# A change to a kernel

A Trainium2 kernel in raw Bass. Each change is traced through the code before it is run; then its result is given, and at the end why.

## The inputs

From the reference program:

~~~python
kernel_name = 'mk_conv_attn_hybrid_d4_conv_nchw128_r4_6cc230'
~~~

The reference program's inputs, by name, type and shape:

~~~text
x: float32 [32, 32, 16, 16]
L0_conv_g: float32 [32]
L0_conv_w_qkv: float32 [384, 32]
L0_conv_mem_kv: float32 [2, 4, 32, 4]
L0_conv_w_out: float32 [32, 128]
L0_conv_b_out: float32 [32]
L1_conv_weight_comp: float32 [32, 169]
L1_conv_kpe: float32 [1, 1, 51, 51]
L2_attn_v_matrix: float32 [4, 8, 1, 32, 32]
L2_attn_q_matrix: float32 [4, 8, 1, 32, 32]
L2_ffn_router_w: float32 [32, 8]
L2_ffn_router_b: float32 [8]
L2_ffn_expert_w: float32 [8, 32, 32]
L2_ffn_expert_b: float32 [8, 32]
L3_attn_Wq: float32 [32, 32]
L3_attn_bq: float32 [32]
L3_attn_Wk: float32 [32, 32]
L3_attn_bk: float32 [32]
L3_attn_Wv: float32 [32, 32]
L3_attn_bv: float32 [32]
L3_attn_Wu: float32 [32, 64]
L3_attn_bu: float32 [64]
L3_attn_pos_w: float32 [1023]
L3_attn_ln_gamma: float32 [64]
L3_attn_ln_beta: float32 [64]
L3_attn_Wf: float32 [64, 32]
L3_attn_bf: float32 [32]
L3_ffn_ffn_w1: float32 [33, 19, 32, 128]
L3_ffn_ffn_b1: float32 [33, 19, 128]
L3_ffn_ffn_w2: float32 [33, 19, 128, 32]
L3_ffn_ffn_b2: float32 [33, 19, 32]
L3_ffn_wq: float32 [33, 19, 32, 32]
L3_ffn_wk: float32 [33, 19, 32, 32]
L3_ffn_wv: float32 [33, 19, 32, 32]
L3_ffn_wo: float32 [33, 19, 32, 32]
L3_ffn_attn_mask: bool [33, 19]
L3_ffn_ffn_mask: bool [33, 19]
~~~

## The kernel

This version passes the check below. Parts that the changes do not touch are left out, as marked.

~~~python
import concourse.bass as bass
import numpy as np
from concourse import mybir
from contextlib import ExitStack
F32 = mybir.dt.float32
BF16 = mybir.dt.bfloat16
I32 = mybir.dt.int32
ALU = mybir.AluOpType
ACT = mybir.ActivationFunctionType
AXX = mybir.AxisListType.X
B, C, H, W = 32, 32, 16, 16
N = H * W
J, G = 4, 8
S = N // 128
COLS = G * N
CH = 512
NCH = COLS // CH
HEADS, DH = 4, 32
MEM = 4
KS, CONV_P = 51, 13
R = H - 1
# ... lines 22 to 25 left out
E = 8
AH, AHD = 4, 8
NB, NOPS, HID = 33, 19, 128
# ... lines 29 to 33 left out
def token_norm(m, sem, name, parts, outs, eps, mean_w, gamma=None, ready=None):
# ... lines 35 to 44 left out
    ps = m.ps
# ... lines 46 to 99 left out
def instance_norm(nc, m, sem, name, src, dst, src_loaded, beside_sp, first_act=None, beside_pool=None, then_act=None):
# ... lines 101 to 103 left out
    inv = sem(name + "_inv")
# ... lines 105 to 123 left out
        def _(act):
            if first_act:
                first_act(act)
            act.wait_ge(moments, G)
            act.activation(m.std8[:, :], m.bag[:, 1:2 * G:2], ACT.Sqrt, bias=m.eps[:, 0:1]).then_inc(std, 1)
            if then_act:
                then_act(act)
        @block.sync
        def _(sp):
            beside_sp(sp)
        if beside_pool:
            @block.gpsimd
            def _(pool):
                beside_pool(pool)
def linear_attention(nc, m, sem):
    ps = m.ps
# ... lines 140 to 196 left out
    with nc.Block() as block:
        @block.tensor
        def _(pe):
# ... lines 200 to 210 left out
            def project(w):
                p, u = order[w]
                j, g = unit(u)
                rows = slice(32 * j, 32 * j + 32)
# ... lines 215 to 287 left out
        def _(dve):
# ... lines 289 to 315 left out
            def normalise(u):
                q = tile(qt, u).rearrange("p j (h d) -> p j h d", h=HEADS)
                st = slice(16 * u, 16 * u + 16)
                dve.wait_ge(qexp_done, u + 1)
                dve.tensor_reduce(by_head(m.qsum[:, st]), q, AXX, ALU.add).then_inc(qsum_ready, 1)
                dve.wait_ge(qsum_ready, u + 1)
                dve.reciprocal(m.qinv[:, st], m.qsum[:, st]).then_inc(qinv_ready, 1)
# ... lines 323 to 359 left out
        def _(act):
# ... lines 361 to 365 left out
            def copy_transposed(p, u):
                j, g = unit(u)
                b = j * G + g
                if p == 0:
                    act.wait_ge(kt_ready, u + 1)
                    act.activation(ekt[:, b:b + 2, :].rearrange("p b n -> p (b n)"), ps[:, 4 + u % 4, :],
                                   ACT.Copy).then_inc(kt_copied, 1)
                else:
                    act.wait_ge(qt_ready, u + 1)
                    act.activation(tile(qf, u), ps[:, 4 + u % 4, :].rearrange("p (j n) -> p j n", j=J),
                                   ACT.Copy).then_inc(qt_copied, 1)
# ... lines 377 to 401 left out
        def _(sp):
            sp.wait_ge(classes, CLASSES)
            sp.dma_start(m.scratch_w, m.wclass[:, :, :]).then_inc(m.classes_stored, 16)
            sp.wait_ge(m.classes_stored, 16)
            sp.wait_ge(qt_copied, UN)
            for half, dst in enumerate((m.bl, m.br)):
                for q in range(8):
                    src = bass.AP(tensor=m.scratch_w.tensor, offset=m.scratch_w.offset + (q + half) * (2 * R + 1),
                                  ap=[[1, W], [CLASSES * (2 * R + 1), C], [1, W]])
                    sp.dma_start(dst[16 * q:16 * q + 16, :, :], src).then_inc(m.loaded_classes, 16)
# ... lines 412 to 431 left out
def peripheral_convolution(nc, m, sem, d):
    ps = m.ps
    zt = m.tmpA
    T = m.big
    yt_ready = sem("cv_zt_ready")
    yt_copied = sem("cv_zt_copied")
    t_ready = sem("cv_t_ready")
    t_copied_a = sem("cv_t_copied_a")
    t_copied_v = sem("cv_t_copied_v")
    turned = sem("cv_turned")
# ... lines 442 to 504 left out
        def _(act):
            for q in range(NCH):
                act.wait_ge(yt_ready, q + 1)
                act.activation(zt[:, :].rearrange("p (s g x) -> p g s x", s=S, g=G)[:, 2 * q:2 * q + 2],
                               ps[:, q, :].rearrange("p (g s x) -> p g s x", g=2, s=S),
                               ACT.Copy).then_inc(yt_copied, 1)
            for w in range(0, NT, 2):
                y, s = divmod(w, S)
                act.wait_ge(t_ready, w + 1)
                act.activation(T[:, s, y, :], ps[:, w % 4, :], ACT.Copy).then_inc(t_copied_a, 1)
            for ci in range(C // 4):
                act.wait_ge(out_ready, ci + 1)
                act.activation(m.co[:, ci, :], ps[:, (4 + ci) % 8, 0:N],
                               ACT.Copy).then_inc(out_copied, 1)
# ... lines 519 to 533 left out
def linear_transformer(nc, m, sem):
    ps = m.ps
# ... lines 536 to 538 left out
    def pair(name):
        return [sem(f"lt_{name}_{hf}") for hf in HALVES]
# ... lines 541 to 546 left out
    m_ready = pair("m_ready")
# ... lines 548 to 559 left out
    def half(t, hf):
# ... lines 561 to 688 left out
def mixture_of_experts(nc, m, sem):
    ps = m.ps
# ... lines 691 to 694 left out
    exp_done = sem("me_exp_done")
# ... lines 696 to 709 left out
    with nc.Block() as block:
# ... lines 711 to 751 left out
        def _(sp):
            sp.wait_ge(norm.done, NCH)
            for j in range(J):
                for e in range(4):
                    sp.dma_start(m.zrep[32 * e:32 * e + 32, j, :], z[32 * j:32 * j + 32, :]).then_inc(repeated, 16)
        def add(dve, k):
# ... lines 758 to 761 left out
        def _(dve):
# ... lines 763 to 769 left out
            l, k, one, sel = (lots(t) for t in (m.lg, m.key, m.one1, m.sel2))
# ... lines 771 to 813 left out
        def _(act):
            norm.act(act)
            act.wait_ge(steps, 3)
            act.activation(m.elg[:, :], m.lg[:, :], ACT.Exp).then_inc(exp_done, 1)
            gt_ps = ps[:, 1:3, :].rearrange("p a n -> p (a n)").bitcast(BF16)
            for h in range(2):
                act.wait_ge(gt_ready, h + 1)
                act.activation(m.gt[:, h * 1024:(h + 1) * 1024], gt_ps[:, h * 1024:(h + 1) * 1024],
                               ACT.Copy).then_inc(gt_copied, 1)
        @block.gpsimd
        def _(pool):
            pool.memset(m.gparts[:, :, 3, :], 0.0).then_inc(parts_made, 1)
def squared_attention(nc, m, sem):
    ps = m.ps
    z = m.z
    vm = m.vm
    vtok = m.tmpA
# ... lines 831 to 834 left out
    split = sem("sa_split")
# ... lines 836 to 851 left out
    pv_ready = sem("sa_pv_ready")
    pv_copied = sem("sa_pv_copied")
    order = [(g, hp, j) for g in range(G) for hp in range(2) for j in range(J)]
    NU = len(order)
# ... lines 856 to 866 left out
    with nc.Block() as block:
        @block.sync
        def _(sp):
            sp.dma_start(m.selqk32[:, :], m.d_selqk).then_inc(sel_loaded, 16)
            for p in range(NPART):
                if p == 0:
                    sp.wait_ge(cast_done, 2 * NCH)
                else:
                    sp.wait_ge(split, NCH * 5 if p == 1 else NCH * 6)
                for j in range(J):
                    sp.dma_start(m.qkstack[32 * p:32 * p + 32, :, j, :],
                                 m.qkparts[32 * j:32 * j + 32, :, p, :]).then_inc(stacked, 16)
        @block.tensor
        def _(pe):
# ... lines 881 to 912 left out
            def scores(u):
# ... lines 914 to 920 left out
                for s in range(S):
                    for k in range(2):
                        rows = slice(64 * k, 64 * k + 64)
# ... lines 924 to 927 left out
            def values(u0):
# ... lines 929 to 932 left out
                for k in range(2):
                    for s in range(S):
                        for u in (u0, u0 + 1):
                            g, hp, j = order[u]
                            h = 2 * hp + k
                            at = 0 if s == 0 else N
# ... lines 939 to 1003 left out
        def _(act):
            norm.act(act)
            for x in range(2):
                for k in range(NCH):
                    c = slice(k * CH, (k + 1) * CH)
                    act.wait_ge(projected, NCH * x + k + 1)
                    act.activation(exact[x][:, c], ps[:, NCH * x + k, :], ACT.Silu,
                                   bias=m.bqk[:, x:x + 1]).then_inc(silu_done, 1)
# ... lines 1012 to 1034 left out
        def _(pool):
            pool.wait_ge(sel_loaded, 16)
            pool.tensor_copy(m.selqk[0:32 * NPART, :, :, :].rearrange("p x a b -> p (x a b)"),
                             m.selqk32[:, :]).then_inc(sel_made, 1)
            pool.wait_ge(v_done, NCH)
            pool.wait_ge(stacked, 16 * NPART * J)
            pool.tensor_tensor(vm[:, :, :, :], vtok[:, :].rearrange("p (t d) -> p t d", d=32).unsqueeze(2)
                               .broadcast_to([128, G * S * J, AH, 32]),
                               m.headmask[:, None, :, :].broadcast_to([128, G * S * J, AH, 32]),
                               ALU.mult).then_inc(v_masked, 1)
            for u in range(1, NU, 2):
                pool.wait_ge(causal_done, u + 1)
                pool.tensor_tensor(diagonal(u), diagonal(u), diagonal(u), ALU.mult).then_inc(diag_squared[1], 1)
    gamma = [(m.gam[:, i:i + 1], m.bet[:, i:i + 1]) for i in range(2)]
    norm = token_norm(m, sem, "sa_norm", [m.sa, m.pa], [m.sa, m.pa], EPS_A, m.blkmean64, gamma)
    u_ready = sem("sa_u_ready")
# ... lines 1051 to 1057 left out
    with nc.Block() as block:
# ... lines 1059 to 1075 left out
        def _(dve):
            norm.dve(dve)
            for w, (i, part) in enumerate(both):
                for k in range(NCH):
                    c = slice(k * CH, (k + 1) * CH)
                    dve.wait_ge(norm.shifted, 2 * k + i + 1)
                    dve.wait_ge(u_ready, NCH * w + k + 1)
                    dve.scalar_tensor_tensor(part[:, c], ps[:, 4 * i + k, :], m.bu[:, i:i + 1], part[:, c],
                                             ALU.add, ALU.mult).then_inc(gated, 1)
            for k in range(NCH):
                c = slice(k * CH, (k + 1) * CH)
                dve.tensor_tensor(m.x[:, c], m.x[:, c], z[:, c], ALU.add).then_inc(summed, 1)
            for k in range(NCH):
# ... lines 1089 to 1091 left out
                dve.tensor_tensor(m.x[:, c], m.x[:, c], m.tmpB[:, c], ALU.add).then_inc(summed, 1)
            last_norm.dve(dve)
        @block.scalar
        def _(act):
            norm.act(act)
            for k in range(NCH):
                act.wait_ge(f_ready, k + 1)
                act.activation(m.tmpB[:, k * CH:(k + 1) * CH], ps[:, k, :], ACT.Relu,
                               bias=m.bf[:, 0:1]).then_inc(relu_done, 1)
            last_norm.act(act)
# ... lines 1102 to 1111 stand in the diff
    dve_through = sem("rb_dve_through")
    cleared = sem("rb_cleared")
    probed = sem("rb_probed")
    loaded = sem("rb_loaded")
    NLOAD = 3
    up_loaded = sem("rb_up_loaded")
    mats_ready = sem("rb_mats_ready")
# ... lines 1119 to 1138 stand in the diff
    z2_ready = sem("rb_z2_ready")
# ... lines 1140 to 1148 stand in the diff
        eng.sem_clear(go_sem)
    def registers(eng, name):
        return [eng.alloc_register(f"{name}_{r}") for r in ("step", "op", "code")]
    with nc.Block() as block:
# ... lines 1153 to 1158 stand in the diff
                at = sp.snap(at, min_val=0, max_val=NB * NOPS - 1)
                def row(t):
                    return t[bass.ds(at, 1)]
                sp.dma_start(m.w1[:, :], row(m.d_w1).broadcast_to([J, C, HID])).then_inc(up_loaded, 16)
                sp.dma_start(m.wsm[:, :, :].rearrange("d k (j c) -> d k j c", j=J),
                             row(m.d_small)[0].rearrange("d (k c) -> d k c", k=4)[:, :, None, :]
                             .broadcast_to([C, 4, J, C])).then_inc(matrices, 16)
                sp.dma_start(m.w2f[:, :], row(m.d_w2)[0]).then_inc(loaded, 16)
                sp.dma_start(m.b1[:, :], row(m.d_b1)[0]).then_inc(loaded, 16)
                sp.dma_start(m.b2[:, :], row(m.d_b2).broadcast_to([J, C, 1])).then_inc(loaded, 16)
                state(sp, go["sp"], regs)
        @block.tensor
        def _(pe):
            regs = registers(pe, "pe")
            def probe():
# ... lines 1174 to 1185 stand in the diff
                                   start=True, stop=True)
                mm.then_inc(mats_ready, 1)
                pe.wait_ge(mats_masked, 2)
# ... lines 1189 to 1254 stand in the diff
                    k, j = divmod(w, J)
                    rows = slice(32 * j, 32 * j + 32)
                    if w >= 6:
                        pe.wait_ge(relu_a if w % 2 == 0 else relu_v, (w - 6) // 2 + 1)
                    pe.matmul(ps[:, w % 6, :], m.w1[rows, :], h[rows, k * CH:(k + 1) * CH],
                              start=True, stop=True).then_inc(z1_ready, 1)
                for w in range(J):
                    up(w)
                for k in range(NCH):
                    for w in range(J * (k + 1), min(J * (k + 2), J * NCH)):
                        up(w)
                    if k == 0:
                        pe.wait_ge(loaded, 16 * NLOAD)
                    if k >= 2:
                        pe.wait_ge(z2_copied, k - 1)
                    pe.wait_ge(relu_a, 2 * (k + 1))
                    pe.wait_ge(relu_v, 2 * (k + 1))
# ... lines 1272 to 1274 left out
                    mm.then_inc(z2_ready, 1)
                pe.wait_ge(z2_copied, NCH)
# ... lines 1277 to 1290 left out
        def _(act):
            regs = registers(act, "act")
            def clear(loads=False):
                act.sem_inc(settled, 1)
                act.wait_ge(probed, 1)
                act.wait_ge(dve_through, 1)
                if loads:
# ... lines 1298 to 1303 stand in the diff
            def attention():
# ... lines 1305 to 1334 stand in the diff
                               bias=m.b2[:, 0:1]).then_inc(z2_copied, 1)
            def feed_forward():
                act.wait_ge(loaded, 16 * NLOAD)
                for k in range(NCH):
                    for j in (0, 2):
                        w = J * k + j
                        act.wait_ge(z1_ready, w + 1)
                        if w >= 8:
                            act.wait_ge(z2_ready, (w - 8) // J + 1)
                        act.activation(m.z1[:, w % 8, :], ps[:, w % 6, :], ACT.Relu, bias=m.b1[:, 0:1]).then_inc(relu_a, 1)
# ... lines 1345 to 1347 left out
                act.wait_ge(z2_copied, NCH)
            clear()
            state(act, go["act"], regs)
            with act.While(lambda: act.snap(regs[0]) < NB):
                with act.If(act.snap(regs[2]) > 1):
                    attention()
                with act.Else():
                    act.nop()
                with act.If(act.snap(regs[2]) < 3):
                    feed_forward()
                with act.Else():
# ... lines 1359 to 1364 stand in the diff
            def choose():
                n = 0
                def step(ins):
                    nonlocal n
                    ins.then_inc(ctl, 1)
                    n += 1
                    dve.wait_ge(ctl, n)
                r, key, one, sc = ps[0:1, 0, 0:NOPS], m.ckey, m.cone, m.csc
                dve.sem_inc(dve_through, 1)
# ... lines 1374 to 1380 left out
                step(dve.tensor_tensor(m.cprod[:, :, :], m.codes[:, :, :],
                                       one[:, None, :].broadcast_to([1, NB + 1, NOPS]), ALU.mult))
                step(dve.tensor_reduce(m.code[:, :], m.cprod[:, :, :], AXX, ALU.add))
                step(dve.scalar_tensor_tensor(m.cand[:, :], m.code[:, :], 0.5, m.ahead[:, :], ALU.is_gt, ALU.mult))
                step(dve.tensor_reduce(sc[:, 2:3], m.cand[:, :], AXX, ALU.max))
                step(dve.scalar_tensor_tensor(m.cand[:, :], m.revstep[:, :], sc[:, 2:3], m.code[:, :],
                                              ALU.is_equal, ALU.mult))
                dve.tensor_reduce(sc[:, 3:4], m.cand[:, :], AXX, ALU.add).then_inc(ctl, 1)
                dve.tensor_scalar(m.lim[:, :], sc[:, 2:3], -1.0, None, ALU.add).then_inc(ctl, 1)
                dve.tensor_scalar(m.state[:, 0:1], sc[:, 2:3], -1.0, float(TOP), ALU.mult, ALU.add).then_inc(ctl, 1)
                dve.tensor_scalar(m.state[:, 1:2], sc[:, 1:2], -1.0, float(TOP), ALU.mult, ALU.add).then_inc(ctl, 1)
                dve.wait_ge(ctl, n + 1)
                dve.tensor_copy(m.state[:, 2:3], sc[:, 3:4]).then_inc(ctl, 1)
                dve.wait_ge(ctl, n + 5)
                dve.wait_ge(cleared, 1)
                for x in (probed, dve_through, cleared, ctl):
                    dve.sem_clear(x)
# ... lines 1398 to 1435 stand in the diff
                    for j in (1, 3):
                        w = J * k + j
                        dve.wait_ge(z1_ready, w + 1)
                        if w >= 8:
                            dve.wait_ge(z2_ready, (w - 8) // J + 1)
                        dve.tensor_scalar(m.z1[:, w % 8, :], ps[:, w % 6, :], m.b1[:, 0:1], 0.0, ALU.add,
                                          ALU.max).then_inc(relu_v, 1)
                dve.wait_ge(relu_v, 2 * NCH)
            choose()
            state(dve, go_dve, regs)
            with dve.While(lambda: dve.snap(regs[0]) < NB):
                with dve.If(dve.snap(regs[2]) > 1):
                    attention()
                with dve.Else():
                    dve.nop()
                with dve.If(dve.snap(regs[2]) < 3):
                    feed_forward()
                with dve.Else():
                    dve.nop()
                choose()
                state(dve, go_dve, regs)
    with nc.Block() as block:
        @block.vector
        def _(dve):
            for k in range(NCH):
                c = slice(k * CH, (k + 1) * CH)
                dve.tensor_tensor(m.x[:, c], m.x[:, c], h[:, c], ALU.add).then_inc(added, 1)
        @block.sync
        def _(sp):
            stored = sem("rb_stored")
            for k in range(NCH):
                sp.wait_ge(added, k + 1)
                sp.dma_start(m.d_out.rearrange("(g j) c n -> (j c) g n", j=J)[:, 2 * k:2 * k + 2, :],
                             m.x[:, k * CH:(k + 1) * CH].rearrange("p (g n) -> p g n", g=2)).then_inc(stored, 16)
            sp.wait_ge(stored, 16 * NCH)
def place(nc, m, ctx):
    def sb(name, shape, dt=F32):
        return ctx.enter_context(nc.sbuf_tensor(name, shape, dt))
    m.ps = ctx.enter_context(nc.psum_tensor("ps", [128, 8, CH], F32))
    R_ = sb("R", [128, 4 * B * N])
# ... lines 1476 to 1479 left out
    m.tmpA = sb("tmpA", [128, COLS])
    m.tmpB, m.rstd = Q_[:, 0:COLS], Q_[:, COLS:2 * COLS]
    def view(at, names, dims, dt=F32, base=R_):
        size = 1
        for d in dims:
            size *= d
        t = base[:, at:at + (size // 2 if dt == BF16 else size)]
        if dt != F32:
            t = t.bitcast(dt)
        if len(dims) == 1:
            return t
        letters = "abcde"[:len(dims)]
        kw = {letters[i]: dims[i] for i in range(1, len(dims))}
        return t.rearrange(f"p ({' '.join(letters)}) -> p {' '.join(letters)}", **kw)
# ... lines 1494 to 1500 left out
    at = 2 * r
# ... lines 1502 to 1510 left out
    at = 3 * r + COLS + 1024
# ... lines 1512 to 1514 left out
    at = 0
# ... lines 1516 to 1528 left out
    m.qkstack = view(3 * r, "", [2, J, COLS], BF16)
    m.selqk = view(COLS, "", [2, 2, 128], BF16, base=P_)
    m.selqk32 = view(COLS + 256, "", [2 * 2 * 128], base=P_)[0:96]
    m.att = view(3 * r, "", [8, 2, 3 * 128])
# ... lines 1533 to 1540 stand in the diff
        for dims in dims_of:
            out.append(view(at, "", dims, base=t))
            at += int(np.prod(dims))
        assert at == t.shape[1]
        return out
    m.early = sb("early", [128, EARLY])
# ... lines 1547 to 1557 left out
    m.identb = sb("identb", [128, 128], BF16)
# ... lines 1559 to 1561 left out
    m.ones32 = sb("ones32", [128, 32])
# ... lines 1563 to 1587 left out
    m.wsm = view(COLS + 12 * N + 6 * CH + 2 * N + 1280, "", [4, 128])[0:C]
    m.w1 = view(0, "", [HID], base=m.early)
    m.w2f = view(128, "", [C], base=m.early)
    m.b1 = sb("b1", [128, 1])
# ... lines 1592 to 1600 stand in the diff
    m.code = sb("code", [1, NB + 1])
    m.cand = sb("cand", [1, NB + 1])
    m.ahead = sb("ahead", [1, NB + 1])
    m.codes = view(COLS + 1024, "", [NB + 1, NOPS], base=P_)[0:1]
# ... lines 1605 to 1640 left out
def load_second(nc, m, sem, d):
# ... lines 1642 to 1648 left out
    left = sem("l2_left")
# ... lines 1650 to 1695 left out
def conv_attn_hybrid(nc, d):
    m = Mem()
    with ExitStack() as ctx:
        def stages(*runs, last=False):
            sems = []
            with ExitStack() as own:
                def sem(name):
                    sems.append(own.enter_context(nc.semaphore(name)))
                    return sems[-1]
                for run, *args in runs:
                    run(nc, m, sem, *args)
                if not last:
                    with nc.Block() as block:
                        @block.gpsimd
                        def _(pool):
                            for s in sems[0::4]:
                                pool.sem_clear(s)
                        @block.vector
                        def _(dve):
                            for s in sems[1::4]:
                                dve.sem_clear(s)
                        @block.scalar
                        def _(act):
                            for s in sems[2::4]:
                                act.sem_clear(s)
                        @block.tensor
                        def _(pe):
                            for s in sems[3::4]:
                                pe.sem_clear(s)
        place(nc, m, ctx)
# ... lines 1726 to 1732 stand in the diff
        m.classes_stored = ctx.enter_context(nc.semaphore("classes_stored"))
        m.loaded_kpe = ctx.enter_context(nc.semaphore("loaded_kpe"))
        stages((load_first, d), (linear_attention,), (load_second, d), (peripheral_convolution, d),
               (linear_transformer,))
        stages((mixture_of_experts,), (squared_attention,),
               (routed_blocks,), last=True)
def constants():
# ... lines 1740 to 1751 left out
    part, j, e = p // 32, p // E % J, p % E
# ... lines 1753 to 1757 left out
    b = np.arange(B)
    own = (p[:, None] // C == b[None, :] % J)[:, None, :] & (b[None, None, :] // J == np.arange(G)[None, :, None])
    out["gather"] = own.astype(f)
# ... lines 1761 to 1766 stand in the diff
        for h in range(AH):
            for term, part_of in enumerate(terms[x]):
                sel[part_of, h, :, x, h // 2, h % 2, term, :] = np.eye(AHD)
# ... lines 1770 to 1778 left out
def kernel(**inputs):
# ... lines 1780 to 1784 left out
    def tile(t):
        return np.tile(t, (J, 1))
# ... lines 1787 to 1791 left out
    def rows(t, n=128):
# ... lines 1793 to 1798 left out
    early = [c["exchange"], c["ol"], c["orr"], tile(a["L0_conv_w_qkv"].T), a["L0_conv_w_out"].T,
             a["L0_conv_mem_kv"][0].reshape(HEADS * DH, MEM),
             np.tile(a["L0_conv_mem_kv"][1].transpose(2, 0, 1).reshape(MEM, HEADS * DH), (B, 1)), c["memmask"],
             tile(a["L0_conv_g"].reshape(C, 1)), tile(a["L0_conv_b_out"].reshape(C, 1)),
             below(a["L1_conv_weight_comp"])]
    lasting = [c["ident"], c["blkone"], c["causal"], c["headmask"].reshape(128, -1), c["ident32"], c["rank"],
               c["jmask"], rows(a["L2_ffn_router_b"]), np.tile(eb, (128 // E, 1)), rows(a["L3_attn_bv"]),
# ... lines 1806 to 1812 left out
              for n in ("q_matrix", "v_matrix")]
    arrays = {
        "x": a["x"].reshape(B, C, N),
# ... lines 1816 to 1821 stand in the diff
                             + [tile(z_mats[1].transpose(1, 0, 2).reshape(32, -1))], axis=1),
        "ew4": ew.reshape(E // 4, 4 * C, C).transpose(1, 0, 2),
        "masks": np.stack([a[f + "attn_mask"], a[f + "ffn_mask"]]).astype(np.int32).reshape(1, 2, NB * NOPS),
# ... lines 1825 to 1840 left out
~~~

## The check

Each version is built for the chip and then run in the instruction-level simulator with its race detector on. The run must end, and the outputs must be finite and agree with the reference within bounds. A version can fail by a data race, a semaphore race, a deadlock, NaN or inf, wrong values, a read of memory that it has not written, or a refusal by the build. The simulator fills memory that was never written with NaN and refuses most reads of bytes that still belong to an earlier tile.

## Change 1, to the kernel above

~~~diff
--- before.py
+++ after.py
@@ -1102,10 +1102,10 @@
 def routed_blocks(nc, m, sem):
     ps = m.ps
     h = m.h
+    m_ps = ps[:, 7, 0:N // 2].bitcast(BF16)
     TOP = 64
-    ut, htok, y0 = m.tmpA, m.tmpB, m.sa
-    NU = 2 * G
-    go = {e: sem("rb_go_" + e) for e in ("sp", "pe", "act")}
+    ut, vtok = m.tmpA, m.tmpB
+    go = {e: sem("rb_go_" + e) for e in ("sp", "pe", "act", "pool")}
     go_dve = sem("rb_go_dve")
     settled = sem("rb_settled")
     matrices = sem("rb_matrices")
@@ -1119,20 +1119,24 @@
     mats_masked = sem("rb_mats_masked")
     u_ready = sem("rb_u_ready")
     u_copied = sem("rb_u_copied")
-    ht_ready = sem("rb_ht_ready")
-    ht_copied = sem("rb_ht_copied")
+    vt_ready = sem("rb_vt_ready")
+    vt_copied = sem("rb_vt_copied")
     s_ready = sem("rb_s_ready")
     max_done = sem("rb_max_done")
-    negated = sem("rb_negated")
+    parts = sem("rb_parts")
+    m_ready = sem("rb_m_ready")
+    m_copied = sem("rb_m_copied")
+    st_ready = sem("rb_st_ready")
     exp_done = sem("rb_exp_done")
-    t_ready = sem("rb_t_ready")
-    t_copied_a = sem("rb_t_copied_a")
-    t_copied_v = sem("rb_t_copied_v")
     pv_ready = sem("rb_pv_ready")
+    y_kept = sem("rb_y_kept")
+    sum_added = sem("rb_sum_added")
     inv_done = sem("rb_inv_done")
-    y0_done = sem("rb_y0_done")
-    y_ready = sem("rb_y_ready")
-    y_copied = sem("rb_y_copied")
+    bc_ready = sem("rb_bc_ready")
+    y_done = sem("rb_y_done")
+    tables = sem("rb_tables")
+    zeroed = sem("rb_zeroed")
+    pool_through = sem("rb_pool_through")
     z1_ready = sem("rb_z1_ready")
     relu_a = sem("rb_relu_a")
     relu_v = sem("rb_relu_v")
@@ -1140,9 +1144,15 @@
     z2_copied = sem("rb_z2_copied")
     ctl = sem("rb_ctl")
     added = sem("rb_added")
-    per_block = [loaded, up_loaded, matrices, mats_ready, mats_masked, u_ready, u_copied, ht_ready, ht_copied, s_ready, max_done, negated,
-                 exp_done, t_ready, t_copied_a, t_copied_v, pv_ready, inv_done, y0_done, y_ready, y_copied,
-                 z1_ready, relu_a, relu_v, z2_ready, z2_copied]
+    per_block = [loaded, up_loaded, matrices, mats_ready, mats_masked, u_ready, u_copied, vt_ready, vt_copied,
+                 s_ready, max_done, parts, m_ready, m_copied, st_ready, exp_done, pv_ready, y_kept, sum_added,
+                 inv_done, bc_ready, y_done, pool_through, z1_ready, relu_a, relu_v, z2_ready, z2_copied]
+    def rows_of(j):
+        return slice(32 * j, 32 * j + 32)
+    def pair(h):
+        return (2, 3) if h == 0 else (0, 1)
+    def scored(g, h):
+        return 2 * g + h + 1
     def state(eng, go_sem, regs):
         eng.wait_ge(go_sem, 1)
         eng.reg_load(regs, m.state[0:1, 0:3])
@@ -1153,6 +1163,7 @@
         @block.sync
         def _(sp):
             regs = registers(sp, "sp")
+            sp.dma_start(m.atab[:, :], m.d_atab).then_inc(tables, 16)
             state(sp, go["sp"], regs)
             with sp.While(lambda: sp.snap(regs[0]) < NB):
                 at = sp.snap(regs[0], min_val=0, max_val=NB - 1) * NOPS + sp.snap(regs[1], min_val=0, max_val=NOPS - 1)
@@ -1174,12 +1185,66 @@
                 pe.wait_ge(settled, 1)
                 pe.transpose(ps[0:1, 0, 0:C], h[0:C, 0:1], m.ident[0:C, 0:C]).then_inc(probed, 1)
                 pe.sem_clear(settled)
+            def scores(g, j, half):
+                cols = slice(g * N, (g + 1) * N)
+                at = g * N + half * 128
+                return pe.matmul(ps[:, j, half * N:(half + 1) * N], ut[rows_of(j), at:at + 128], h[rows_of(j), cols],
+                                 start=True, stop=True)
+            def shift(g, j):
+                return pe.matmul(ps[:, 4 + j % 2, :].rearrange("p (t n) -> p t n", t=S), m.sel[rows_of(j), g, :],
+                                 m.mrow[rows_of(j), g % 2, None, :].broadcast_to([32, S, N]),
+                                 start=True, stop=False)
+            def turned(g, j, t):
+                at = g * N + t * 128
+                return pe.matmul(ps[:, 4 + j % 2, t * N:(t + 1) * N], h[rows_of(j), at:at + 128],
+                                 ut[rows_of(j), g * N:(g + 1) * N], start=False, stop=(t == S - 1))
+            def pair_scores(g, h_):
+                for half in range(S):
+                    for j in pair(h_):
+                        mm = scores(g, j, half)
+                mm.then_inc(s_ready, 1)
+            def maxima(g):
+                pe.wait_ge(parts, 4 * (g + 1))
+                for s in range(S):
+                    mm = pe.transpose(m_ps[:, s * 128:(s + 1) * 128],
+                                      m.parts[:, g % 2, s, :, :].rearrange("p j r -> p (j r)"), m.identb[:, :])
+                mm.then_inc(m_ready, 1)
+            def pair_turned(g, i):
+                a, b = 2 * i, 2 * i + 1
+                if i == 0:
+                    pe.wait_ge(m_copied, g + 1)
+                if 2 * g + i > 0:
+                    pe.wait_ge(exp_done, 2 * g + i)
+                shift(g, a)
+                shift(g, b)
+                ahead = g + 2 < G
+                if ahead:
+                    pe.wait_ge(max_done, scored(g + 1, i))
+                for t in range(S):
+                    if ahead:
+                        for j in pair(i):
+                            mm = scores(g + 2, j, t)
+                        if t == S - 1:
+                            mm.then_inc(s_ready, 1)
+                    turned(g, a, t)
+                    mm = turned(g, b, t)
+                mm.then_inc(st_ready, 1)
+            def values(g):
+                pe.wait_ge(exp_done, 2 * (g + 1))
+                if g >= 1:
+                    pe.wait_ge(y_kept, g)
+                for t in range(S):
+                    for j in range(J):
+                        at = (2 * g + t) * 128 + 32 * j
+                        pe.matmul(ps[rows_of(j), 6, 0:N], vtok[:, at:at + 32],
+                                  m.et[:, g % 2, j, t * N:(t + 1) * N], start=(t == 0), stop=(t == S - 1))
+            def sums(g):
+                for t in range(S):
+                    for j in range(J):
+                        mm = pe.matmul(ps[rows_of(j), 6, N:2 * N], m.oneg[:, g, :],
+                                       m.et[:, g % 2, j, t * N:(t + 1) * N], start=(t == 0), stop=(t == S - 1))
+                mm.then_inc(pv_ready, 1)
             def attention():
-                for q in range(NCH):
-                    for i in range(4):
-                        t = 4 * q + i
-                        mm = pe.transpose(ps[:, q, i * 128:(i + 1) * 128], h[:, t * 128:(t + 1) * 128], m.ident[:, :])
-                    mm.then_inc(ht_ready, 1)
                 pe.wait_ge(matrices, 16)
                 for i, (a, b) in enumerate(((0, 1), (2, 3))):
                     mm = pe.matmul(ps[:, 6 + i, 0:128], m.wsm[:, a, :], m.wsm[:, b, :],
@@ -1189,66 +1254,40 @@
                 for k in range(NCH):
                     pe.matmul(ps[:, 4 + k, :], m.sabd[:, :], h[:, k * CH:(k + 1) * CH],
                               start=True, stop=True).then_inc(u_ready, 1)
-                def scores(u):
-                    g, jp = divmod(u, 2)
-                    if u == 0:
-                        pe.wait_ge(ht_copied, NCH)
-                    if u % 4 == 0:
-                        pe.wait_ge(u_copied, u // 4 + 1)
-                    if u >= 2:
-                        pe.wait_ge(exp_done, 4 * (u - 1))
-                    for s in range(S):
-                        for i in range(2):
-                            rows = slice(32 * (2 * jp + i), 32 * (2 * jp + i) + 32)
-                            mm = pe.matmul(ps[:, 2 * (u % 2) + i, s * N:(s + 1) * N],
-                                           ut[rows, g * N + s * 128:g * N + (s + 1) * 128],
-                                           h[rows, g * N:(g + 1) * N], start=True, stop=True)
-                    mm.then_inc(s_ready, 1)
-                def transposes(u):
-                    pe.wait_ge(exp_done, 4 * (u + 1))
-                    if u == 0:
-                        pe.wait_ge(u_copied, NCH)
-                    if u >= 1:
-                        pe.wait_ge(t_copied_a, u)
-                        pe.wait_ge(t_copied_v, u)
-                    for i in range(2):
-                        for s in range(S):
-                            for ms in range(S):
-                                at = (2 * i + s) * N + ms * 128
-                                mm = pe.transpose(ps[:, 4 + i, ms * N + s * 128:ms * N + s * 128 + 128],
-                                                  m.ex[:, u % 2, at:at + 128], m.ident[:, :])
-                    mm.then_inc(t_ready, 1)
-                def values(u):
-                    g, jp = divmod(u, 2)
-                    if jp == 0 and g >= 2:
-                        pe.wait_ge(y0_done, g - 1)
-                    pe.wait_ge(t_copied_a, u + 1)
-                    pe.wait_ge(t_copied_v, u + 1)
-                    for part in range(2):
-                        for s in range(S):
-                            t = 2 * g + s
-                            for i in range(2):
-                                j = 2 * jp + i
-                                rows = slice(32 * j, 32 * j + 32)
-                                lhsT = htok[:, t * 128 + 32 * j:t * 128 + 32 * j + 32] if part == 0 else m.ones32[:, :]
-                                mm = pe.matmul(ps[rows, 6 + g % 2, part * N:(part + 1) * N], lhsT,
-                                               m.ext[:, u % 2, (2 * i + s) * N:(2 * i + s + 1) * N],
-                                               start=(s == 0), stop=(s == S - 1))
-                    mm.then_inc(pv_ready, 1)
-                scores(0)
-                scores(1)
-                for u in range(NU):
-                    transposes(u)
-                    if u + 2 < NU:
-                        scores(u + 2)
-                    if u >= 1:
-                        values(u - 1)
-                values(NU - 1)
-                for k in range(NCH):
-                    pe.wait_ge(y0_done, 2 * (k + 1))
-                    pe.matmul(ps[:, k, :], m.vobd[:, :], y0[:, k * CH:(k + 1) * CH],
-                              start=True, stop=True).then_inc(y_ready, 1)
-                pe.wait_ge(y_copied, NCH)
+                pe.wait_ge(u_copied, 1)
+                pair_scores(0, 0)
+                pair_scores(0, 1)
+                for q in range(NCH):
+                    pe.wait_ge(u_copied, q + 1)
+                    for i in range(4):
+                        t = 4 * q + i
+                        mm = pe.matmul(ps[:, 4 + q, i * 128:(i + 1) * 128], h[:, t * 128:(t + 1) * 128], m.vobd[:, :],
+                                       start=True, stop=True)
+                    mm.then_inc(vt_ready, 1)
+                for i in range(2):
+                    pe.wait_ge(max_done, scored(0, i))
+                    pair_scores(1, i)
+                pe.wait_ge(vt_copied, NCH)
+                pe.wait_ge(tables, 16)
+                maxima(0)
+                for g in range(G):
+                    pair_turned(g, 0)
+                    if g >= 1:
+                        values(g - 1)
+                    if g + 1 < G:
+                        maxima(g + 1)
+                    pair_turned(g, 1)
+                    if g >= 1:
+                        sums(g - 1)
+                values(G - 1)
+                sums(G - 1)
+                pe.wait_ge(inv_done, 1)
+                for g in range(G):
+                    mm = pe.matmul(ps[:, g // 2, (g % 2) * N:(g % 2) * N + N], m.bcast[:, g, :], m.inv[:, :],
+                                   start=True, stop=True)
+                    if g % 2:
+                        mm.then_inc(bc_ready, 1)
+                pe.wait_ge(y_done, NCH)
             def feed_forward():
                 pe.wait_ge(up_loaded, 16)
                 def up(w):
@@ -1298,6 +1337,7 @@
                     act.wait_ge(matrices, 16)
                     act.wait_ge(up_loaded, 16)
                     act.wait_ge(loaded, 16 * NLOAD)
+                    act.wait_ge(pool_through, 1)
                 for x in per_block:
                     act.sem_clear(x)
                 act.sem_inc(cleared, 1)
@@ -1305,30 +1345,22 @@
                 for k in range(NCH):
                     act.wait_ge(u_ready, k + 1)
                     act.activation(ut[:, k * CH:(k + 1) * CH], ps[:, 4 + k, :], ACT.Copy).then_inc(u_copied, 1)
-                def copy_transposed(u):
-                    act.wait_ge(t_ready, u + 1)
-                    if u >= 2:
-                        act.wait_ge(pv_ready, u - 1)
-                    act.activation(m.ext[:, u % 2, 0:2 * N], ps[:, 4, :], ACT.Copy).then_inc(t_copied_a, 1)
-                    if u % 2:
-                        act.activation(m.ext[:, u % 2, 2 * N:4 * N], ps[:, 5, :], ACT.Copy).then_inc(t_copied_v, 1)
-                for u in range(NU):
-                    act.wait_ge(negated, u + 1)
-                    if u >= 2:
-                        act.wait_ge(t_ready, u - 1)
+                for k in range(NCH):
+                    act.wait_ge(vt_ready, k + 1)
+                    act.activation(vtok[:, k * CH:(k + 1) * CH], ps[:, 4 + k, :], ACT.Copy).then_inc(vt_copied, 1)
+                def keep(g):
+                    act.wait_ge(pv_ready, g + 1)
+                    act.activation(m.yz[:, g, :], ps[:, 6, :], ACT.Copy).then_inc(y_kept, 1)
+                for g in range(G):
                     for i in range(2):
-                        for s in range(S):
-                            q = 2 * i + s
-                            act.activation(m.ex[:, u % 2, q * N:(q + 1) * N],
-                                           ps[:, 2 * (u % 2) + i, s * N:(s + 1) * N], ACT.Exp,
-                                           bias=m.negmx[:, u, q:q + 1]).then_inc(exp_done, 1)
-                    if u >= 1:
-                        copy_transposed(u - 1)
-                copy_transposed(NU - 1)
-                for k in range(NCH):
-                    act.wait_ge(y_ready, k + 1)
-                    act.activation(h[:, k * CH:(k + 1) * CH], ps[:, k, :], ACT.Copy).then_inc(y_copied, 1)
-                act.wait_ge(y_copied, NCH)
+                        act.wait_ge(st_ready, 2 * g + i + 1)
+                        if g >= 2 and i == 0:
+                            act.wait_ge(pv_ready, g - 1)
+                        act.activation(m.et[:, g % 2, 2 * i:2 * i + 2, :], ps[:, 4:6, :], ACT.Exp).then_inc(exp_done, 1)
+                    if g >= 1:
+                        keep(g - 1)
+                keep(G - 1)
+                act.wait_ge(y_done, NCH)
             def down(k):
                 act.wait_ge(z2_ready, k + 1)
                 act.activation(h[:, k * CH:(k + 1) * CH], ps[:, 6 + k % 2, :], ACT.Identity,
@@ -1359,6 +1391,46 @@
                     act.nop()
                 clear(loads=True)
                 state(act, go["act"], regs)
+        @block.gpsimd
+        def _(pool):
+            regs = registers(pool, "pool")
+            pool.memset(m.parts[:, :, :, :, :], 0.0).then_inc(zeroed, 1)
+            pool.wait_ge(zeroed, 1)
+            def split(g):
+                mx = m.mx[:, g, :].rearrange("p (j s) -> p s j", s=S)
+                part = [m.parts[:, g % 2, :, :, 3 * g + i] for i in range(3)]
+                pool.wait_ge(max_done, scored(g, 1))
+                if g >= 2:
+                    pool.wait_ge(m_ready, g - 1)
+                pool.tensor_copy(part[0], mx).then_inc(parts, 1)
+                pool.wait_ge(parts, 4 * g + 1)
+                pool.tensor_tensor(m.left[:, :, :], mx, part[0], ALU.subtract).then_inc(parts, 1)
+                pool.wait_ge(parts, 4 * g + 2)
+                pool.tensor_copy(part[1], m.left[:, :, :]).then_inc(parts, 1)
+                pool.wait_ge(parts, 4 * g + 3)
+                pool.tensor_tensor(part[2], m.left[:, :, :], part[1], ALU.subtract).then_inc(parts, 1)
+            def add_sums(g):
+                pool.wait_ge(y_kept, g + 1)
+                if g == 0:
+                    pool.tensor_copy(m.acc[:, :], m.yz[:, 0, N:2 * N]).then_inc(sum_added, 1)
+                else:
+                    pool.wait_ge(sum_added, g)
+                    pool.tensor_tensor(m.acc[:, :], m.acc[:, :], m.yz[:, g, N:2 * N], ALU.add).then_inc(sum_added, 1)
+            def attention():
+                for g in range(G):
+                    split(g)
+                    if g >= 3:
+                        add_sums(g - 3)
+                for g in range(G - 3, G):
+                    add_sums(g)
+            state(pool, go["pool"], regs)
+            with pool.While(lambda: pool.snap(regs[0]) < NB):
+                with pool.If(pool.snap(regs[2]) > 1):
+                    attention()
+                with pool.Else():
+                    pool.nop()
+                pool.sem_inc(pool_through, 1)
+                state(pool, go["pool"], regs)
         @block.vector
         def _(dve):
             regs = registers(dve, "dve")
@@ -1398,38 +1470,37 @@
                 for x in list(go.values()) + [go_dve]:
                     dve.sem_inc(x, 1)
             def attention():
-                for q in range(NCH):
-                    dve.wait_ge(ht_ready, q + 1)
-                    dve.tensor_copy(htok[:, q * CH:(q + 1) * CH], ps[:, q, :]).then_inc(ht_copied, 1)
                 dve.wait_ge(mats_ready, 1)
                 dve.scalar_tensor_tensor(m.sabd[:, :], ps[:, 6, 0:128], float(C) ** -0.5, m.blkone[:, :],
                                          ALU.mult, ALU.mult).then_inc(mats_masked, 1)
                 dve.tensor_tensor(m.vobd[:, :], ps[:, 7, 0:128], m.blkone[:, :], ALU.mult).then_inc(mats_masked, 1)
-                def copy_transposed(u):
-                    dve.wait_ge(t_ready, u + 1)
-                    if u >= 2:
-                        dve.wait_ge(pv_ready, u - 1)
-                    dve.tensor_copy(m.ext[:, u % 2, 2 * N:4 * N], ps[:, 5, :]).then_inc(t_copied_v, 1)
-                def normalise(g):
-                    dve.wait_ge(pv_ready, 2 * (g + 1))
-                    dve.reciprocal(m.rd[:, g % 2, :], ps[:, 6 + g % 2, N:2 * N]).then_inc(inv_done, 1)
-                    dve.wait_ge(inv_done, g + 1)
-                    dve.tensor_tensor(y0[:, g * N:(g + 1) * N], ps[:, 6 + g % 2, 0:N], m.rd[:, g % 2, :],
-                                      ALU.mult).then_inc(y0_done, 1)
-                for u in range(NU):
-                    dve.wait_ge(s_ready, u + 1)
-                    b = 2 * (u % 2)
-                    dve.tensor_reduce(m.mx[:, u, :], ps[:, b:b + 2, :].rearrange("p i (s m) -> p (i s) m", s=S),
+                def maximum(g, h_):
+                    a = pair(h_)[0]
+                    dve.wait_ge(s_ready, scored(g, h_))
+                    dve.tensor_reduce(m.mx[:, g, 2 * a:2 * a + 4], ps[:, a:a + 2, :].rearrange("p i (s m) -> p (i s) m", s=S),
                                       AXX, ALU.max).then_inc(max_done, 1)
-                    dve.wait_ge(max_done, u + 1)
-                    dve.tensor_scalar(m.negmx[:, u, :], m.mx[:, u, :], -1.0, None, ALU.mult).then_inc(negated, 1)
-                    if u % 2:
-                        copy_transposed(u - 1)
-                    if u >= 4 and u % 2 == 0:
-                        normalise((u - 4) // 2)
-                normalise(G - 2)
-                normalise(G - 1)
-                dve.wait_ge(y0_done, G)
+                def copy_maxima(g):
+                    dve.wait_ge(m_ready, g + 1)
+                    dve.tensor_copy(m.mrow[:, g % 2, :], m_ps).then_inc(m_copied, 1)
+                for g in range(2):
+                    for i in range(2):
+                        maximum(g, i)
+                copy_maxima(0)
+                for g in range(G):
+                    if g + 2 < G:
+                        maximum(g + 2, 0)
+                    if g + 1 < G:
+                        copy_maxima(g + 1)
+                    if g + 2 < G:
+                        maximum(g + 2, 1)
+                dve.wait_ge(sum_added, G)
+                dve.reciprocal(m.inv[:, :], m.acc[:, :]).then_inc(inv_done, 1)
+                for k in range(NCH):
+                    dve.wait_ge(bc_ready, k + 1)
+                    dve.tensor_tensor(h[:, k * CH:(k + 1) * CH].rearrange("p (g n) -> p g n", g=2),
+                                      m.yz[:, 2 * k:2 * k + 2, 0:N], ps[:, k, :].rearrange("p (g n) -> p g n", g=2),
+                                      ALU.mult).then_inc(y_done, 1)
+                dve.wait_ge(y_done, NCH)
             def feed_forward():
                 dve.wait_ge(loaded, 16 * NLOAD)
                 for k in range(NCH):
@@ -1533,8 +1604,18 @@
     m.sa = view(3 * r + 8 * 768, "", [COLS])
     m.pa = P_[:, 0:COLS]
     m.h = view(0, "", [COLS])
-    m.ex = view(2 * r, "", [2, 4 * N])
-    m.ext = view(2 * r + 8 * N, "", [2, 4 * N])
+    m.et = view(2 * r, "", [2, J, S * N])
+    m.yz = view(2 * r + 4096, "", [G, 2 * N])
+    m.atab = view(3 * r, "", [512 + 256 + 1024])
+    m.sel = view(3 * r, "", [G, 128], BF16)
+    m.oneg = view(3 * r + 512, "", [G, 32])
+    m.bcast = view(3 * r + 768, "", [G, 128])
+    m.parts = view(3 * r + 1792, "", [2, S, J, 32], BF16)
+    m.mrow = view(3 * r + 2048, "", [2, N], BF16)
+    m.mx = view(3 * r + 2304, "", [G, J * S])
+    m.left = view(3 * r + 2368, "", [S, J])
+    m.inv = view(3 * r + 2432, "", [N])
+    m.acc = view(3 * r + 2688, "", [N])
     m.z1 = view(2 * r - 8 * CH, "", [8, CH])
     def packed(t, dims_of):
         out, at = [], 0
@@ -1592,9 +1673,6 @@
     m.b2 = sb("b2", [128, 1])
     m.sabd = view(COLS + 12 * N + 6 * CH + 2 * N + 1024, "", [128])
     m.vobd = view(COLS + 12 * N + 6 * CH + 2 * N + 1152, "", [128])
-    m.mx = view(160, "", [2 * G, 2 * S], base=m.early)
-    m.negmx = view(224, "", [2 * G, 2 * S], base=m.early)
-    m.rd = view(COLS + 12 * N + 6 * CH, "", [2, N])
     m.state = sb("state", [1, 4], I32)
     m.ckey = sb("ckey", [1, NOPS])
     m.cone = sb("cone", [1, NOPS])
@@ -1726,7 +1804,7 @@
         m.scratch_w = nc.dram_tensor("scratch_w", [C, CLASSES, 2 * R + 1], F32, kind="Internal").ap()
         m.scratch_x = nc.dram_tensor("scratch_x", [B, C, N], F32, kind="Internal").ap()
         m.d_out = d.out
-        m.d_selqk = d.selqk
+        m.d_selqk, m.d_atab = d.selqk, d.atab
         m.d_small, m.d_w1, m.d_w2, m.d_b1, m.d_b2 = d.small4, d.w1, d.w2, d.b1, d.b2
         m.loaded = ctx.enter_context(nc.semaphore("loaded"))
         m.loaded_classes = ctx.enter_context(nc.semaphore("loaded_classes"))
@@ -1761,6 +1839,13 @@
     out["scatter"] = own.transpose(2, 1, 0).astype(f)
     out["headmask"] = np.broadcast_to(np.arange(32)[None, :] // AHD == np.arange(AH)[:, None],
                                       (128, AH, 32)).astype(f)
+    r = p % 32
+    sel = (r[:, None] // 3 == np.arange(G))[:, :, None] & np.ones(128, bool)
+    sel = np.where(sel, np.uint16(0xBF80), np.uint16(0)).reshape(128, -1).view(f)
+    oneg = (np.arange(32) % G == np.arange(G)[:, None]).astype(f)
+    bcast = (r[:, None, None] == np.arange(G)[None, :, None]) & (p[:, None, None] // 32 == p[None, None, :] // 32)
+    out["atab"] = np.concatenate([sel, np.broadcast_to(oneg.reshape(1, -1), (128, G * 32)),
+                                  bcast.astype(f).reshape(128, -1)], axis=1)
     terms = ((0, 0, 0, 1, 1, 2), (0, 1, 2, 0, 1, 0))
     sel = np.zeros((3, AH, AHD, 2, 2, 2, 8, AHD), f)
     for x in range(2):
@@ -1816,6 +1901,7 @@
         "early": np.concatenate(early, axis=1),
         "lasting": np.concatenate(lasting, axis=1),
         "gather": c["gather"], "scatter": c["scatter"], "sele": c["sele"], "selqk": c["selqk"],
+        "atab": c["atab"],
         "kpe": a["L1_conv_kpe"].reshape(KS, KS)[::-1, ::-1],
         "pos_w": a["L3_attn_pos_w"][::-1],
         "qv": np.concatenate([diagonal(t) for t in z_mats[0]]
~~~

### Trace

1. The hunks in order.
- Names: `m_ps` is bank 7 columns 0:128 as 256 bf16; `vtok` is tmpB; `go` gains "pool"; the semaphore set and `per_block` are renewed, with `tables` and `zeroed` outside it.
- SP: one DMA of `m.atab`, signalling `tables`.
- PE attention: scores in banks 0-3, shift plus turned scores in 4-5, values and sums in 6, maxima transposes in 7, then a broadcast of inverses in 0-3.
- ACT: copies vtok, exponentiates banks 4:6, keeps bank 6 in `yz`; `clear` waits for `pool_through`.
- Pool: a new program that runs split and add_sums and follows `state`.
- DVE: maxima, copies to `mrow`, reciprocal, and the final product into h.
- Views in R_; constants `sel`, `oneg`, `bcast`; a new input `atab`.

2. Space and overlap. From 2r, et takes 2·4·512 = 4096 words and yz 8·512 = 4096, against an offset of 4096. From 3r: atab 512+256+1024 = 1792, parts 512 bf16 = 256 words to 2048, mrow 256 to 2304, mx 64 to 2368, left 8, inv 2432 to 2688, acc to 2944. m.sa begins at 3r+6144. z1 ends at 2r. The new views do not meet each other. The definition of r is left out; h, wsm and sabd sit at low offsets.

3. Tables. `sel` is uint16 0xBF80, which is bf16 -1.0, where r//3 == g. 1024 halves viewed as f32 make 512 words, which matches the bf16 view. `oneg[:, g]` is 1 in output columns with i%8 == g, so summing over g leaves row 32j+i holding the denominator of g = i%8. `bcast` picks row r == g of the same j block. The arithmetic closes. PE waits `tables` 16 before the first use.

4. Are the maxima indexed alike? maximum(0,0) reads banks 2:4 and writes mx[0, 4:8], index 2j+s; split reads "(j s)". The split puts three bf16 parts in columns 3g+i, at most 23 of 32; the rest were set to zero by the memset, and stale columns of g-2 meet a zero in `sel`. The transpose gives rows (j r) and columns s·128+token. Shift broadcasts -max over both t, and turned adds h·ut with start=False in the same bank. The result is [key, query], as values needs.

5. PSUM groups and row tiles. Shift(g,a) and turned(g,a,·) write bank 4 from one row tile, and b writes bank 5. Scores for j write bank j only. The Trainium skill's PSUM page warns of different row tiles in one bank × quadrant; the next pair waits `exp_done >= 2g+i` before reusing 4 and 5, so no two row tiles meet. In bank 6, the sums' start clears bits of finished values only; column tiles lie in separate quadrants.

6. Bank reuse by hand. pair_scores(0,0) in banks 2,3, then (0,1) in 0,1; (1,0) waits max_done 1. Bank 7 goes wsm product, u chunk 3, vt chunk 3, m_ps, the last three behind mats_masked 2, u_copied 4 and vt_copied 4. For g=3, i=1: `max_done >= scored(4,1)` = 10, exactly the maximum that read banks 0,1. At g=7 no scores are issued ahead. values(g) waits y_kept g, so bank 6 is evacuated. The broadcast waits inv_done, after all maxima. Closed.

7. SBUF slots. et[g%2] is rewritten after pv_ready g-1, meaning sums(g-2) finished. mrow[g%2] is copied after m_ready g+1, and the TensorE page states that matmuls complete in program order, so shift(g-2) is done. parts[g%2] waits m_ready g-1. left is guarded by the chain of parts counts. yz is read by DVE after sum_added 8, which follows y_kept 8.

8. Deadlock? PE iteration 0 gives s_ready 5; DVE takes max(2,0), copy(1), max(2,1); maxima(1) needs parts 8, from max_done 4. Pool's split(4) stands behind add_sums(0), which needs y_kept 1 and so sums(0) in PE iteration 1; maxima(4) is needed only in iteration 3. At the end add_sums(5..7) follow keep(5..7). No cycle.

9. Semaphore clears. ACT clears per_block after probed, dve_through and, with loads, pool_through. Each final count is consumed: parts by PE, sum_added by DVE, y_done by PE, ACT and DVE. go["pool"] is cleared by Pool before pool_through, and DVE increments it only after `cleared`. That closes.

10. The new reader of m.state. Pool runs `state(pool, go["pool"], regs)`: a wait, then `eng.reg_load(regs, m.state[0:1, 0:3])`. DVE rewrites m.state in the next choose(). Is Pool's read ordered before that write? DVE writes `dve.tensor_scalar(m.state[:, 0:1], ...)` and `m.state[:, 2:3]` first, and only then runs `dve.wait_ge(cleared, 1)`. Pool's report, pool_through, is waited by ACT ahead of `cleared`; it comes too late for the write.

11. The other readers, for comparison. ACT does `act.sem_inc(settled, 1)`, PE waits settled before its probe, and DVE needs that probe. SP loads registers before its DMAs, and the PE waits those DMAs through `matrices` or `loaded`. Pool has no such path: settled is raised by ACT before it waits pool_through. Lines 1374 to 1380 are left out, but they are unchanged, and no older semaphore is incremented by Pool.

12. By step kind. With code 2 or 3, DVE waits `sum_added` G, incremented by Pool after its load, so the read is ordered. With code 1, Pool takes `pool.nop()`, then sem_inc, and DVE runs feed_forward with only PE, DMA and its own waits. Nothing then orders Pool's load of step n against DVE's write for step n+1. The skill overview says that engines are unsynchronized. In time the load comes long before the write, so values would come out right, yet the pair is unordered.

13. Weighing. Arithmetic, banks and counts hold. The forecast is a data race on m.state between Pool's reg_load and DVE's write, after the first feed-forward-only step. It depends on the masks holding such a step, which the separate attention and feed-forward branches suggest, and on the detector counting register loads as reads. If either fails, the likely outcome is a pass.

Verdict before the run: it fails with a data race (chance of passing: 42 in 100).

### Result

The version failed with a data race.

~~~text
RaceCondition: Single-core race (core 0)
WRITE(state) without proper synchronization with prior op READ(state) which is Pool_sequencer instruction #153, but this WRITE is only synchronized with Pool_sequencer instructions through #149.
Prior Instruction I-5511 :  PL TensorLoad wait:S[rb_go_pool]>=1 out=[R[Pool_pool_step], R[Pool_pool_op], R[Pool_pool_code]] in=[dt.int32@state_set:[[4, 1], [1, 3]]] 
Current Instruction I-5794 : DVE TensorScalarPtr out=[dt.int32@state_set:[[4, 1], [1, 1]]] in=[dt.float32@csc_set+2:[[8, 1], [1, 1]], -1, 64] op0=AluOpType.mult reverse0=False op1=AluOpType.add reverse1=False apply_transpose=False is_tensor_scalar_addr=False is_scalar_tensor_tensor=False is_tensor_tensor_scan=False negate_second_output=False  update:S[rb_ctl]++1
~~~

## Trying a fix

Steps 10 to 12 found it: the READ is Pool's `reg_load` (I-5511), the WRITE is DVE's `tensor_scalar` to `m.state` (I-5794), and ordering reaches only Pool #149. DVE must see `pool_through` before raising `dve_through`; waited for later, ACT could already have cleared it.

~~~diff
--- before.py
+++ after.py
@@ -1524,4 +1524,5 @@
                 with dve.Else():
                     dve.nop()
+                dve.wait_ge(pool_through, 1)
                 choose()
                 state(dve, go_dve, regs)
~~~

Pool raises `pool_through` after its load in both branches, so every later write of `m.state` follows the read. The first `choose()` has no earlier reader and stays without the wait. ACT clears `pool_through` only after `dve_through`, which DVE raises after the new wait, so the count of 1 cannot vanish early. Pool needs nothing from the `choose()` behind the new wait before its increment, so no cycle arises. The main risk is a second fault hidden in the new attention code. Chance of passing: 85 in 100.

The patched version passed the check.

The run confirms that the wait removes the reported race and that no second fault shows in the simulator; the patched version was not run on a chip. It cures the fault. The wait orders more than the state writes: the whole of `choose()` now starts after Pool's report. ACT's `act.wait_ge(pool_through, 1)` now looks redundant, since ACT also waits for `dve_through`.

## Why change 1 failed

The rule that decides the case is that separate engines are ordered only by semaphores, as the Trainium skill's architecture page has it. A reader's report has to reach the writer, directly or through other engines, before the write, and a report that reaches only a later wait does not order it.

Before the change `m.state` had no Pool reader in this loop, and the paths in step 11 covered the others. A chip could load mixed registers if Pool lagged; whether it ever lags that far is not run, so harm is unclear.

The trace in hindsight. Steps 10 to 12 reached the reported pair. Among the recounted values that hold are scored(4,1) = 10, parts 8 before maxima(1), and the 6144 offset.

Step 11 leans on left-out lines for DVE's wait on the probe. Step 12's "the load comes long before the write" and step 13's masks are guesses. The result settles that the detector counts register loads as reads. It does not print which kind of step was running; a feed-forward-only step is the likely one. The patched version's pass leaves the banks, counts and space of steps 2 to 8 without objection in the simulator. It also keeps step 9's clear of `pool_through` by ACT, now with DVE as a second waiter, and that clear stands because ACT waits for `dve_through` first.

To carry over. When an engine is added to a loop that reloads shared control state, check on every branch, including the one where it does nothing, that its read is ordered before the writer's next write, not merely before a later wait.
